# A change to a kernel

A Trainium2 kernel in raw Bass. Each change is traced through the code before it is run; then its result is given, and at the end why.

## The inputs

From the reference program:

~~~python
kernel_name = 'mk_gnn_preln_d1_gnn_r8_98e71b'
_drawn_inputs = setup_inputs
def setup_inputs(seed: int=0):
    np.random.seed(seed)
    _w = jnp.asarray
    def _rec_inputs():
        import jax
        import jax.numpy as jnp
        _gk = jax.random.key(seed)
        x = -0.0005121 + 1.001 * jax.random.normal(jax.random.fold_in(_gk, 1), (12500, 64), jnp.float32)
        _s = jax.random.randint(jax.random.fold_in(_gk, 2), (100000,), 0, 12500, jnp.int32)
        _d = jax.random.randint(jax.random.fold_in(_gk, 3), (100000,), 0, 12500, jnp.int32)
        _loop = jnp.arange(12500, dtype=jnp.int32)
        src = jnp.concatenate([_s, _d, _loop])
        dst = jnp.concatenate([_d, _s, _loop])
        _o = jnp.argsort(dst, stable=True)
        src = src[_o]
        dst = dst[_o]
        edge_weight1 = jax.random.uniform(jax.random.fold_in(_gk, 12), (212500, 1), jnp.float32, 0.0, 0.999999)
        return (x, src, dst, edge_weight1)
    x, src, dst, edge_weight1 = _rec_inputs()
    def _L0_gnn_setup():
        import jax, jax.numpy as jnp
        import numpy as np
        N_NODES = 6250
        N_EDGES = 100000
        NODE_NF = 64
        HIDDEN_NF = 128
        def _linear_params(key, fan_in, fan_out):
            kw, kb = jax.random.split(key)
            bound = 1.0 / np.sqrt(fan_in)
            W = jax.random.uniform(kw, (fan_in, fan_out), minval=-bound, maxval=bound, dtype=jnp.float32)
            b = jax.random.uniform(kb, (fan_out,), minval=-bound, maxval=bound, dtype=jnp.float32)
            return (W, b)
        key = jax.random.key(seed)
        ks = jax.random.split(key, 8)
        h = jax.random.normal(ks[0], (N_NODES, NODE_NF), dtype=jnp.float32)
        row = jax.random.randint(ks[1], (N_EDGES,), 0, N_NODES)
        col = jax.random.randint(ks[2], (N_EDGES,), 0, N_NODES)
        dist = jax.random.uniform(ks[3], (N_EDGES, 1), dtype=jnp.float32)
        eW1, eb1 = _linear_params(ks[4], 2 * NODE_NF + 1, HIDDEN_NF)
        eW2, eb2 = _linear_params(ks[5], HIDDEN_NF, HIDDEN_NF)
        nW1, nb1 = _linear_params(ks[6], HIDDEN_NF + NODE_NF, HIDDEN_NF)
        nW2, nb2 = _linear_params(ks[7], HIDDEN_NF, NODE_NF)
        return {'h': h, 'row': row, 'col': col, 'dist': dist, 'eW1': eW1, 'eb1': eb1, 'eW2': eW2, 'eb2': eb2, 'nW1': nW1, 'nb1': nb1, 'nW2': nW2, 'nb2': nb2}
    _L0_gnn_all = _L0_gnn_setup()
    _L0_gnn_in = {k: v for k, v in _L0_gnn_all.items() if k in ('eW1', 'eb1', 'eW2', 'eb2', 'nW1', 'nb1', 'nW2', 'nb2')}
    del _L0_gnn_all
    return {'x': x, 'src': src, 'dst': dst, 'edge_weight1': edge_weight1, 'L0_gnn_eW1': _L0_gnn_in['eW1'], 'L0_gnn_eb1': _L0_gnn_in['eb1'], 'L0_gnn_eW2': _L0_gnn_in['eW2'], 'L0_gnn_eb2': _L0_gnn_in['eb2'], 'L0_gnn_nW1': _L0_gnn_in['nW1'], 'L0_gnn_nb1': _L0_gnn_in['nb1'], 'L0_gnn_nW2': _L0_gnn_in['nW2'], 'L0_gnn_nb2': _L0_gnn_in['nb2']}
def setup_inputs(seed=0):
    import zlib
    import numpy as np
    out = dict(_drawn_inputs(seed))
    spreads = {}
    factors = {'edge_weight1': 43.543, 'L0_gnn_eb1': 2.706, 'L0_gnn_nb1': 4.602}
    for name, (base, spread) in spreads.items():
        noise = np.random.default_rng([zlib.crc32(name.encode()), seed]).standard_normal(out[name].shape)
        drawn = base * np.exp(spread * noise) if base else spread * noise
        out[name] = jnp.asarray(drawn.astype(out[name].dtype))
    for name, factor in factors.items():
        out[name] = (out[name] * factor).astype(out[name].dtype)
    return out
~~~

## The kernel

This version passes the check below. Parts that the changes do not touch are left out, as marked.

~~~python
import concourse.bass as bass
from concourse import mybir
from contextlib import ExitStack
N, NF, HF = 12500, 64, 128
E = 212500
P = 128
NB = (N + P - 1) // P
NPAD = NB * P
LAST = N - (NB - 1) * P
NBIN = NB + 1
C = 1664
LASTC = E - (P - 1) * C
GC = 4
SC = 32
NS = C // SC
LR = 4
R = 1 << LR
CHB = ((SC * P + NBIN * (R - 1)) // R + NBIN + P - 1) // P
# ... lines 19 to 33 stand in the diff
HC = SC // 2
# ... lines 35 to 38 left out
MARK = 0x4000
# ... lines 40 to 54 stand in the diff
    rows_d = rec_d[0:TRASH, :].rearrange("c (r w) -> (c r) w", w=4)
    q_d = nc.dram_tensor("q_d", (NPAD, HF), fp32).ap()
    hT_d = nc.dram_tensor("hT_d", (NF, NPAD + P), fp32).ap()
    u_d = nc.dram_tensor("u_d", (HF, NPAD), fp32).ap()
    with ExitStack() as ctx:
        def sb(name, shape, dt):
            return ctx.enter_context(nc.sbuf_tensor(name, shape, dt))
        def sem(name):
            return ctx.enter_context(nc.semaphore(name))
        iof = sb("iof", [P, P], fp32)
        iob = sb("iob", [P, P], bf16)
        pidx = sb("pidx", [P, 1], fp32)
        identf = sb("identf", [P, P], fp32)
        identb = sb("identb", [P, P], bf16)
        ones = sb("ones", [P, P], bf16)
# ... lines 70 to 81 stand in the diff
        W1ab = sb("W1ab", [NF, 2, HF], fp32)
        c_bc = sb("c_bc", [P, HF], fp32)
# ... lines 84 to 89 left out
        nb1c = sb("nb1c", [HF, 1], fp32)
# ... lines 91 to 97 left out
        AGG = BIG
# ... lines 99 to 103 left out
        AO = [part(o1 + k * GC * P // 2, GC * P // 2).bitcast(fp16).rearrange("p (c a) -> p c a", a=P) for k in range(4)]
        o1 += 2 * GC * P
        BV = [part(o1 + k * 4 * PW, 4 * PW).bitcast(fp16).rearrange("p (c n) -> p c n", n=PW) for k in range(3)]
# ... lines 107 to 109 left out
        HOT = SC * NBIN
        OHA = part(o1, HOT).bitcast(bf16)
        VTAIL = part(o1 + HOT, NPL * 5 * SC).bitcast(bf16)
        REC = [part(k * CW * 4, CW * 4) for k in range(4)]
# ... lines 114 to 119 stand in the diff
        NH = C // HC
# ... lines 121 to 124 left out
        HD = (NBIN + 15) // 16
# ... lines 126 to 131 left out
        CNT = scratch(HD, NH * 8).bitcast(fp16).rearrange("p (s l) -> p s l", l=16)
# ... lines 133 to 155 left out
        GA = sb("GA", [P, 4 * U * HF], fp32)
        used = [0]
        def ga(shape, dt):
            o, used[0] = used[0], used[0] + shape[1]
            assert used[0] <= 4 * U * HF
            t = GA[:, o:o + shape[1]]
            return t if dt == fp32 else t.bitcast(dt)
# ... lines 163 to 171 left out
        SI = ga([P, NS], fp32)
# ... lines 173 to 178 stand in the diff
        PX = ga([P, 2 * SC], i32)
        MSK = ga([P, NJ], i32)
        BITS = ga([P, CB2], i32)
# ... lines 182 to 220 stand in the diff
            o1 += cols
            assert o1 <= 3584
            return ED[:, o1 - cols:o1]
        SIDE = [ed(R * 4) for k in range(4)]
        XI, SJ, S1, AIX = ed(NS + 1), ed(NS), ed(NS), ed(NS).bitcast(i32)
# ... lines 226 to 232 stand in the diff
        BTt = [ed(2 * P).bitcast(bf16) for k in range(2)]
        assert o1 <= 3072
        SELC = ED[:, CH // 2:CH // 2 + 4 * CW].bitcast(bf16).rearrange("p (c b) -> p c b", b=CW)
        assert CH // 2 + 4 * CW <= CH
        banks = [ctx.enter_context(nc.psum_tensor(f"bk{i}", [P, 512], fp32)) for i in range(8)]
        TRb = banks[4][:, 256:512].bitcast(bf16)
        PZ = [banks[2 + k][:, 0:PW] for k in range(2)]
        DZ = [banks[2 + k][:, PW:PW + 3 * CHB] for k in range(2)]
        XTb = banks[6][:, 256:512].bitcast(bf16)
        TPb = banks[0][:, :].bitcast(bf16)[:, 0:512]
# ... lines 243 to 256 stand in the diff
        NW = 12
        def blocks(g, engine):
# ... lines 259 to 264 stand in the diff
        OFF = 2 * NU + 6
        NSLOT = NR + NU
# ... lines 267 to 270 left out
        when = {x: n for n, x in enumerate(x for x in map(step, range(NSLOT)) if x)}
# ... lines 272 to 283 left out
        def flip_at(t):
            for d in (2, 3):
                if t % 2 == OFF % 2 and bits_at(t - d) is not None:
# ... lines 287 to 293 stand in the diff
                t0 = 24 + 30 * q
# ... lines 295 to 302 left out
        def stage_out(e, q):
            e.wait_ge(s["ht"], 2 * (q + 1))
            e.dma_start(hT_d[:, q * CB * P:(q + 1) * CB * P], HT[q % 2][:, :]).then_inc(s_hq[q % 2], 16)
            if q == NCH - 1:
                e.dma_start(hT_d[:, NPAD:NPAD + P], HT[q % 2][:, 0:P]).then_inc(s_hq[q % 2], 16)
# ... lines 308 to 313 stand in the diff
            w, rows = size(c)
            return t[c * 512:c * 512 + w, :].rearrange("(p j) f -> p (j f)", j=4)
        @block.sync
        def _(e):
# ... lines 318 to 351 left out
            for t in range(32, OFF + 8 * (NS + 2)):
# ... lines 353 to 359 left out
                if (t - OFF - 23) % 8 == 0 and 0 <= q < NS:
                    side(q)
# ... lines 362 to 409 stand in the diff
        def _(e):
            e.memset(SRC[:, LASTC:C], NB * P).then_inc(s["ms"], 1)
            e.memset(DST[:, LASTC:C], 0).then_inc(s["ms"], 1)
            e.memset(TWv[:, LASTC:C], 0.0).then_inc(s["ms"], 1)
# ... lines 414 to 419 left out
            e.memset(onef[:, :], 1.0).then_inc(s["io"], 1)
            e.memset(epsc[:, :], EPS).then_inc(s["ep"], 1)
            iv = INI.rearrange("p (r w) -> p r w", w=4)
            e.memset(INI, 0).then_inc(s["cst"], 1)
            e.wait_ge(s["cst"], 1)
# ... lines 425 to 431 stand in the diff
            e.memset(BITS[:, :], 0).then_inc(s["cst"], 1)
# ... lines 433 to 459 left out
            for v in range(8 * (NS + 2) + 4):
# ... lines 461 to 464 left out
                for q, c in ((v // 8 - 1, v % 8 - 4), (v // 8 - 2, v % 8 + 4)):
                    if 0 <= q < NS and 0 <= c < CHB:
# ... lines 467 to 485 stand in the diff
            def link(ins):
                own[0] += 1
                ins.then_inc(s_v, 1)
                e.wait_ge(s_v, own[0])
# ... lines 490 to 495 left out
            e.tensor_scalar(iw, iw, 13, MARK << 16, ALU.logical_shift_left, ALU.bitwise_or).then_inc(s["ini"], 1)
# ... lines 497 to 594 left out
            def values(n):
# ... lines 596 to 604 left out
                elif n == 3:
                    e.wait_ge(s["ed"], 48)
                    e.tensor_single_scalar(DST, DST, MARK, op=ALU.bitwise_or).then_inc(s["vp"], 1)
                elif n == 4:
                    e.tensor_scalar(T32, TWI, LOW, MARK, ALU.bitwise_and, ALU.bitwise_or).then_inc(s["vp"], 1)
                elif n == 5:
# ... lines 611 to 626 stand in the diff
                link(e.tensor_scalar(dd[:, :], dd[:, :], cl[:, 1:2], None, ALU.mult))
                link(e.scalar_tensor_tensor(out=dl[:, :], in0=SI[:, :], scalar=cl[:, 2:3], in1=dd[:, :],
                                            op0=ALU.mult, op1=ALU.add))
                e.sem_inc(s["df"], 1)
# ... lines 631 to 686 left out
            def indexed(q):
# ... lines 688 to 704 stand in the diff
                X = XC[q % 2]
                nx = sum(16 * (1 + (r == NCH - 1)) for r in range(q % 2, q + 1, 2))
# ... lines 707 to 711 left out
                e.sem_inc(s["xm"], 1)
                if q == NCH - 3:
                    e.memset(X[:, CB - 1, :], 0.0).then_inc(s["ms"], 1)
            def norm2(q, _):
                e.wait_ge(s["rt"], q + 1)
                link(e.reciprocal(st[:, 3, :], st[:, 3, :]))
                e.sem_inc(s["rcp"], 1)
            node = node_steps(((0, 0, norm1), (0, 3, norm2)))
            e.wait_ge(s["zero"], 16 * 16)
            for t in range(NR + OFF + 4):
                v = t - OFF
# ... lines 723 to 729 stand in the diff
                    differences()
                elif 6 <= t <= 18 and t % 2 == 0:
# ... lines 732 to 740 left out
                if v >= 8 and v % 8 == 3:
# ... lines 742 to 749 stand in the diff
            cur = b2_bc
# ... lines 751 to 761 left out
            link(e.memset(AGG[:, 16 * CW:NPAD], 0.0))
# ... lines 763 to 831 stand in the diff
                t = XR[c % 6][0:rows, :]
# ... lines 833 to 852 stand in the diff
            def warm(bank=7):
                e.matmul(banks[bank][:, :], ones[:, :],
                         ones[:, :].rearrange("p (a b) -> p a b", a=1).broadcast_to([P, 4, P]), start=True, stop=True)
            for k in range(20):
                warm()
            ring = (0, 1, 3, 5, 6, 7)
# ... lines 859 to 992 left out
            for t in range(NR + OFF + 4):
# ... lines 994 to 1012 left out
                if 0 <= v < NR:
                    matchrow(v)
# ... lines 1015 to 1030 stand in the diff
                e.wait_ge(s["oh"], g + 1)
                ge(e, s["oT"], g)
                for u in range(tiles(g)):
                    last = e.transpose(TPb[:, u * P:(u + 1) * P], OHb[k][:, u, :], identb[:, :])
                last.then_inc(s["tp"], 1)
            def mB(g, k):
                vs = blocks(g, mybir.EngineType.PE)
                e.wait_ge(s["oT"], g + 1)
                e.wait_ge(s["st"], g + 1)
# ... lines 1040 to 1046 stand in the diff
                last.then_inc(s["z1"], 1)
# ... lines 1048 to 1057 left out
            def mD(g, k):
                e.wait_ge(s["e2"], g + 1)
                e.wait_ge(s["of"], g + 1)
                ge(e, s["ad"], (g - 1) * U + 1)
                for u in range(tiles(g)):
                    last = e.matmul(banks[6 + k % 2][:, u * P:(u + 1) * P], E2[k % 2][:, u * HF:(u + 1) * HF],
                                    OHf[k][:, u, :], start=True, stop=True)
# ... lines 1065 to 1071 stand in the diff
                e.matmul(banks[1][:, 0:P], nW1a[:, :], HU, start=True, stop=True).then_inc(s["um"], 1)
# ... lines 1073 to 1093 left out
                e.wait_ge(s["ad"], (FINAL + c) * U + tiles(FINAL + c) + 1)
# ... lines 1095 to 1129 left out
        def _(e):
# ... lines 1131 to 1231 left out
            def tcopy(g, k):
                e.wait_ge(s["tp"], g + 1)
                ge(e, s["z1"], g - 1)
                n = tiles(g) * P
                e.activation(OHT[k % 2][:, 0:n], TPb[:, 0:n], ACT.Copy).then_inc(s["oT"], 1)
                ge(e, s["ap"], g - 3)
                e.activation(OHf[k][:, 0:tiles(g), :], OHb[k][:, 0:tiles(g), :], ACT.Copy).then_inc(s["of"], 1)
            def silu1(g, k):
                e.wait_ge(s["z1"], g + 1)
                ge(e, s["z2"], g - 1)
                n = tiles(g) * P
                e.activation(E1[k % 2][:, 0:n], banks[2][:, 0:n], ACT.Silu, bias=eb1c[:, :]).then_inc(s["e1"], 1)
            def silu2(g, k):
                e.wait_ge(s["z2"], g + 1)
                ge(e, s["ap"], g - 1)
                n = tiles(g) * HF
                e.activation(E2[k % 2][:, 0:n], banks[4][:, 0:n], ACT.Silu).then_inc(s["e2"], 1)
            def load_h(i):
                e.dma_start(HU, hT_d[:, ds(i * P, P)]).then_inc(s["hl"], 16)
            def node_part(i):
                e.wait_ge(s["um"], i + 1)
# ... lines 1253 to 1304 stand in the diff
    import numpy as _np
# ... lines 1306 to 1317 left out
~~~

## The check

Each version is built for the chip and then run in the instruction-level simulator with its race detector on. The run must end, and the outputs must be finite and agree with the reference within bounds. A version can fail by a data race, a semaphore race, a deadlock, NaN or inf, wrong values, a read of memory that it has not written, or a refusal by the build. The simulator fills memory that was never written with NaN and refuses most reads of bytes that still belong to an earlier tile. The race detector takes semaphore waits and drains, with what follows from them, as order. Queue order serves between TensorE's matmuls and transposes, except in the row-tile case below; on another engine it does not order a compute instruction's write after an earlier compute instruction's read, whatever the distance. It also counts as data races, when nothing orders them, two engines on one PSUM bank and 32-partition quadrant, reads included; two matmuls from different row tiles of one tiling mode into one bank and quadrant; and two Pool instructions in which different Q7 cores both read or both write the same 16 partitions, the cores being counted from each operand's start partition. A wait on an engine's compute instruction covers its earlier compute instructions. Most reads of SBUF or PSUM bytes last written under another tensor's name are refused, padding included.

## Change 1, to the kernel above

~~~diff
--- before.py
+++ after.py
@@ -19,15 +19,24 @@
 CH = CHB * P
 CW = CHB * R
 U = 4
-NG = 440
-NT = NG * U
-TRASH = NT * P // R
+CPT = P // R
+NCK = E // R + NB
+NTL = (NCK + CPT - 1) // CPT
+NV = NTL + NB - 1
+NG = (NV + U - 1) // U
+BT16 = 16
+ND16 = (NTL + BT16 - 1) // BT16
+VR = 224
+NVR = (NV + VR - 1) // VR
+NFR = ((NTL + U - 1) // U + VR - 1) // VR
+RING = 256
+GR = 16
+TRASH = ND16 * BT16 * CPT
 SIDE0 = TRASH + NS * CH
-CPT = P // R
-assert E // R + NB * CPT <= NT * CPT
+assert NV == 1770 and NG == 443 and NTL == 1673
 NFC = N // 512
 LASTF = (N - NFC * 512) // 4
-assert NFC * 512 + 4 * LASTF == N and NG % 8 == 0
+assert NFC * 512 + 4 * LASTF == N
 EPS = 1e-5
 POSB = 13
 ND = 24 - POSB
@@ -40,15 +49,18 @@
 LOW = 0x1FFF
 ROWS = [2 * (j % NJ) + j // NJ for j in range(NBT)]
 CB2 = 16
-FINAL = (E // P + 3) // U
-TAIL = (FINAL + 1) // 8 * 8
 NF2 = NFC + 1
-assert (NG - 1) * U < E // P + NB <= NT and FINAL + NFC == NG - 1
+FINAL = NG - 1 - NFC
+TAIL = FINAL // 8 * 8
+def last_visit(b):
+    return (E // R + b) // CPT + b
+assert all(last_visit(min(4 * c + 3, NB - 1)) // U <= FINAL + c for c in range(NF2))
 def ge(eng, sem, val):
     if not isinstance(val, int) or val > 0:
         eng.wait_ge(sem, val)
 def gnn(nc, x, src, dst, ew, eW1, eb1, eW2, eb2, nW1, nb1, nW2, nb2, out):
     fp32, bf16, i32, fp16 = mybir.dt.float32, mybir.dt.bfloat16, mybir.dt.int32, mybir.dt.float16
+    i16 = mybir.dt.int16
     ALU, ACT, AX = mybir.AluOpType, mybir.ActivationFunctionType, mybir.AxisListType
     ds = bass.ds
     rec_d = nc.dram_tensor("rec_d", (SIDE0 + 4 * P, R * 4), fp32).ap()
@@ -70,12 +82,14 @@
         negb = sb("negb", [P, P], bf16)
         onef = sb("onef", [1, 1], fp32)
         Ls = sb("Ls", [P, P], bf16)
-        LATE = sb("LATE", [P, NT], i32)
+        LATE = sb("LATE", [P, 5 * NVR * VR // U], i32)
         BT = LATE[0:1, :]
+        VT = LATE[64:65, :]
+        FREE = LATE[96:97, :]
         LD = LATE[:, 0:ND * P // 2].bitcast(bf16).rearrange("p (k a) -> p k a", a=P)
         BK = LATE[:, ND * P // 2:(ND * P + C) // 2].bitcast(bf16)
         IO4 = LATE[:, (ND * P + C) // 2:(ND * P + C) // 2 + 2 * NBIN].bitcast(bf16).rearrange("p (b r) -> p b r", r=4)
-        assert (ND * P + C) // 2 + 2 * NBIN <= NT
+        assert (ND * P + C) // 2 + 2 * NBIN <= 5 * NVR * VR // U
         Um = sb("Um", [P, P], bf16)
         NMI = sb("NMI", [P, P], bf16)
         onesf = sb("onesf", [P, P], fp32)
@@ -114,6 +128,18 @@
         assert o1 + HOT + NPL * 5 * SC <= NPAD and 16 * CW <= C
         OHS = sb("OHS", [P, 2 * HOT], bf16)
         OH = [t.rearrange("p (u b r) -> p u b r", r=4, b=NBIN) for t in (OHA, OHS[:, :])]
+        MK = OHS[:, 3072:3072 + NVR * VR]
+        assert 3072 + NVR * VR <= 4864 and 4864 + 1024 <= 2 * HOT
+        oo = 0
+        def late(cols):
+            nonlocal oo
+            oo += 2 * cols
+            assert oo <= 3072
+            return OHS[:, oo - 2 * cols:oo].bitcast(fp32)
+        VM = [late(VR) for k in range(2)]
+        V1, V2 = late(VR // 2).bitcast(bf16), late(VR // 2).bitcast(bf16)
+        V3, VI = late(VR), late(VR).bitcast(i32)
+        WR, SH = late(P), late(P)
         TWv = P3all[:, 0:2 * C].bitcast(fp32)
         TWI = P3all[:, 0:2 * C].bitcast(i32)
         BKN, LO = (P3all[:, a * C:(a + 1) * C] for a in (2, 3))
@@ -173,6 +199,9 @@
         IDX = [ga([P, CHB], i32) for k in range(4)]
         cl = ga([P, 8], fp32)
         cli = ga([P, 1], i32)
+        vt = ga([P, 8], fp32)
+        vti = ga([P, 2], i32)
+        vtb = ga([P, 1], fp32).bitcast(bf16)
         POS = [ga([P, 2 * SC], fp32) for k in range(2)]
         PI = ga([P, 2 * SC], i32)
         PA = ga([P, 2 * SC], i32)
@@ -182,39 +211,42 @@
         SELR = ga([P, GC * P], fp32).bitcast(bf16).rearrange("p (h k a) -> p h k a", h=2, a=P)
         CB = 7
         NCH = NB // CB
-        XC = [sb(f"XC{j}", [P, CB, NF], fp32) for j in range(2)]
-        XM = sb("XM", [P, CB, NF], fp32)
-        SQ = sb("SQ", [P, CB, NF], fp32)
-        H = [sb(f"H{j}", [P, CB, NF], fp32) for j in range(2)]
+        XN = sb("XN", [P, 6 * CB * NF], fp32)
+        XC0, XC1, XM, SQ, H0, H1 = (XN[:, j * CB * NF:(j + 1) * CB * NF].rearrange("p (b f) -> p b f", f=NF)
+                                    for j in range(6))
+        XC, H = [XC0, XC1], [H0, H1]
         st = sb("st", [P, 4, CB], fp32)
         b2s = XM[:, 0:3, :].rearrange("p a f -> p (a f)").bitcast(bf16).rearrange("p (q f) -> p q f", f=HF)
         b2r = SQ[:, 0:2, :].rearrange("p a f -> p (a f)")
-        HT = [sb(f"HT{j}", [NF, CB * P], fp32) for j in range(2)]
+        HTa = [sb(f"HT{j}", [P, CB * P], fp32) for j in range(2)]
+        HT = [t[0:NF, :] for t in HTa]
         QSall = sb("QS", [P, 2 * CB * HF], fp32)
         QS = [QSall[:, j * CB * HF:(j + 1) * CB * HF].rearrange("p (b f) -> p b f", f=HF) for j in range(2)]
         T32 = QSall[:, 0:C].bitcast(i32)
         BG = 4
         RW = [sb(f"RW{k}", [P, BG * U, 4], fp32) for k in range(2)]
-        LI = [sb(f"LI{k}", [P, BG * U], i32) for k in range(2)]
-        EW = [sb(f"EW{k}", [P, BG * U], i32) for k in range(2)]
-        IX = [sb(f"IX{k}", [P, BG * U], i32) for k in range(2)]
+        IX = HTa[1][:, 0:RING].bitcast(i32)
+        EW = HTa[1][:, RING:2 * RING]
+        LI = HTa[1][:, 2 * RING:2 * RING + RING // 2].bitcast(bf16)
         LOWS = [sb(f"LOWS{k}", [P, BG * U], i32) for k in range(2)]
-        G = [GA[:, k * HF:(k + 1) * HF] for k in range(4 * U)]
+        G = [GA[:, k * HF:(k + 1) * HF] for k in range(GR)]
+        GV = [XN[:, 1536 + k * HF:1536 + (k + 1) * HF] for k in range(2 * U)]
+        assert 1536 + 2 * U * HF <= 6 * CB * NF and GR == 4 * U
         OHb = [OHS[:, k * 512:(k + 1) * 512].rearrange("p (u a) -> p u a", a=P) for k in range(4)]
         OHT = [OHS[:, 2048 + k * 512:2048 + (k + 1) * 512] for k in range(2)]
         ED = sb("ED", [P, 8 * 512], fp32)
         OHf = [ED[:, k * 512:(k + 1) * 512].rearrange("p (u a) -> p u a", a=P) for k in range(4)]
         E1 = [ED[:, (4 + k) * 512:(5 + k) * 512] for k in range(2)]
         E2 = [ED[:, (6 + k) * 512:(7 + k) * 512] for k in range(2)]
-        UR = [OHS[:, 3072 + k * 1024:3072 + (k + 1) * 1024].bitcast(fp32) for k in range(3)] + [sb("UR", [P, 512], fp32)]
+        UR = [OHS[:, 4864:5888].bitcast(fp32), HTa[0][:, P:P + 512], sb("UR", [P, 512], fp32)[:, :]]
         F1 = [QSall[:, HF + k * 512:HF + (k + 1) * 512] for k in range(3)]
         OT = [sb(f"OT{k}", [NF, 512], fp32) for k in range(2)]
-        XR = [t[:, 0:4, :].rearrange("p a f -> p (a f)") for t in (XC[0], XC[1], XM, SQ, H[0], H[1])]
+        XR = [XN[:, k * 256:(k + 1) * 256] for k in range(6)]
         IOJ = ED[:, 0:CH // 2].bitcast(fp16)
-        IR = (NT + 15) // 16
+        IR = ND16 * BT16 // 16
         INI = ED[:, 3072:3072 + IR * 4]
         DCI = ED[:, CH:CH + CHB]
-        IOT = ED[:, 3584:3584 + NG]
+        IOT, IO8 = ED[:, 3584:3584 + VR], ED[:, 3584 + VR:3584 + 2 * VR]
         o1 = CH + CHB
         def ed(cols):
             nonlocal o1
@@ -226,7 +258,6 @@
         ee3 = ed(NS * 3 // 2).bitcast(bf16).rearrange("p (s k) -> p s k", k=3)
         lT = ed(NS)
         MM = ed(CH // 2 + 1).bitcast(bf16)
-        MT = ed(256).bitcast(bf16)
         T16 = [ed(SC * CB2 // 2) for k in range(2)]
         T16b = [t.bitcast(bf16).rearrange("p (c j) -> p c j", j=CB2) for t in T16]
         T16i = [t.bitcast(i32).rearrange("p (c j) -> p c j", j=CB2 // 2) for t in T16]
@@ -243,14 +274,14 @@
         HU = HT[0][:, 0:P]
         US = QS[0][:, 0, :]
         names = ("hl um uc us fa es sp bt pk oq sm cs rr hc cst io w ms ed edc o1 f1 cc lb tl tb df dq m mb o2 p2 tt cm bo vw cb tr tc dc da co vp xs x8 xt sl bv a1 so mm dd dr up rec ai sd0 sd1 sd2 sd3 acc ix "
-                 "xm sq h t1 ht pq p1 r1 r2 p2c p3 rcp ep dk qc fin htd qd ini scat0 scat1 scat2 scat3 "
+                 "xm sq h t1 ht pq p1 r1 r2 p2c p3 rcp ep dk qc fin htd qd ini scat0 scat1 scat2 scat3 va vb arr free "
                  "oh st ad tp z1 z2 ap oT of e1 e2 zero var rt hd fz fu ft fc fo fd outs one").split()
         s = {n: sem("s_" + n) for n in names}
         s_x = [sem(f"s_x{j}") for j in range(2)]
         s_hq = [sem(f"s_hq{j}") for j in range(2)]
         s_rec = [sem(f"s_rec{k}") for k in range(2)]
-        s_g = [sem(f"s_g{k}") for k in range(4 * U)]
-        s_fx = [sem(f"s_fx{k}") for k in range(4)]
+        s_g = [sem(f"s_g{k}") for k in range(GR)]
+        s_fx = [sem(f"s_fx{k}") for k in range(3)]
         s_fy = [sem(f"s_fy{k}") for k in range(6)]
         s_out = [sem(f"s_out{k}") for k in range(6)]
         s_v = sem("s_v")
@@ -259,6 +290,12 @@
             return nc.values_load_multi_w_load_instructions(
                 BT[0:1, ds(g * U, U)], engines=[engine], min_val=0, max_val=(NB - 1) * P,
                 skip_runtime_bounds_check_because="BT is clipped to them when it is made")[1]
+        def visits(g):
+            vs = nc.values_load_multi_w_load_instructions(
+                VT[0:1, 5 * g:5 * g + 5], engines=[mybir.EngineType.DVE], min_val=0, max_val=NTL,
+                skip_runtime_bounds_check_because="they are tile numbers, clipped when they are made")[1]
+            return [nc.s_assert_within(v, 0, RING - 1, skip_runtime_bounds_check_because="a tile's place in the ring")
+                    for v in vs[0:U]] + [vs[U] & 2047]
         block = ctx.enter_context(nc.Block())
         NU = 2 * SC // GC
         NR = NS // 2 * NU
@@ -287,7 +324,7 @@
                     return bits_at(t - d)
             return None
         def tiles(g):
-            return E // P + NB - (NG - 1) * U if isinstance(g, int) and g == NG - 1 else U
+            return NV - (NG - 1) * U if isinstance(g, int) and g == NG - 1 else U
         def node_steps(parts):
             at = {}
             for q in range(NCH):
@@ -308,6 +345,9 @@
             e.wait_ge(s["qc"], CB * (q + 1))
             e.dma_start(q_d[q * CB * P:(q + 1) * CB * P, :].rearrange("(b p) f -> p b f", p=P),
                         QS[q % 2][:, :, :]).then_inc(s_hq[q % 2], 16)
+        def tile_groups():
+            return rows_d.rearrange("(g u p) w -> p g u w", p=P, u=BT16)
+        ONSP = NF2 - 6
         def size(c):
             return (512, P) if c < NFC else (4 * LASTF, LASTF)
         def nodes(t, c):
@@ -362,48 +402,24 @@
             for k in range(4):
                 e.wait_ge(s[f"scat{k}"], 16 * CHB * (NS // 4))
             e.wait_ge(s["acc"], 16 * (NS + 1))
-            rg = rows_d.rearrange("(g u p) w -> p g u w", p=P, u=BG * U)
-            def load_rec(i, k):
-                ge(e, s["ix"], i * 2 + (k - 1))
-                e.dma_start(RW[k][:, :, :], rg[:, ds(i * 2 + k, 1), :, :].rearrange("p a u w -> p (a u) w"))\
+            rg = tile_groups()
+            for k in range(2):
+                e.dma_start(RW[k][:, :, :], rg[:, k:k + 1, :, :].rearrange("p a u w -> p (a u) w"))\
                  .then_inc(s_rec[k], 16)
-            for k in range(2):
-                load_rec(0, k)
-            with e.Fori(1, TAIL // (2 * BG)) as i:
-                for k in range(2):
-                    load_rec(i, k)
-            def load_u(c):
-                ge(e, s["fd"], c - 3)
-                w, rows = size(c)
-                e.dma_start(UR[c % 4][:, 0:w], u_d[:, c * 512:c * 512 + w]).then_inc(s_fx[c % 4], 16)
-            def load_nodes(c):
-                if c >= 6:
-                    e.wait_ge(s_out[c % 6], 16 * (c // 6))
-                w, rows = size(c)
-                e.dma_start(XR[c % 6][0:rows, :], nodes(x, c)).then_inc(s_fy[c % 6], 16)
-            def store(c):
+            e.wait_ge(s["bt"], NVR + NFR)
+            last = (NTL - 1) // 4 - 4
+            for t in range(NTL):
+                e.wait_ge(s_g[t % GR], 16 * (t // GR + 1))
+                e.sem_inc(s["arr"], 1)
+                j = t // 4 - 2
+                if t % 4 == 3 and 0 <= j <= last:
+                    f = e.value_load(FREE[0:1, j:j + 1], min_val=1, max_val=NG)
+                    e.wait_ge(s["st"], f)
+                    e.sem_inc(s["free"], 1)
+            for c in range(ONSP, NF2):
                 e.wait_ge(s["fo"], c + 1)
                 w, rows = size(c)
                 e.dma_start(nodes(out, c), XR[c % 6][0:rows, :]).then_inc(s_out[c % 6], 16)
-            left = list(range(TAIL // BG, NG // BG))
-            for b in left[:2]:
-                load_rec(b // 2, b % 2)
-            e.wait_ge(s["us"], 16 * NB)
-            for c in range(4):
-                load_u(c)
-            for c in range(5):
-                load_nodes(c)
-            for b in left[2:5]:
-                load_rec(b // 2, b % 2)
-            for c in range(NF2):
-                if c + 4 < NF2:
-                    load_u(c + 4)
-                if c == 4:
-                    for b in left[5:]:
-                        load_rec(b // 2, b % 2)
-                store(c)
-                if c + 5 < NF2:
-                    load_nodes(c + 5)
             for k in range(6):
                 e.wait_ge(s_out[k], 16 * ((NF2 - 1 - k) // 6 + 1))
         @block.gpsimd
@@ -425,7 +441,8 @@
             e.iota(iv[:, :, 1:2].bitcast(i32), pattern=[[1, IR], [0, 1]], base=0, channel_multiplier=97,
                    allow_small_or_imprecise_dtypes=True).then_inc(s["io"], 1)
             for t, pat, b0, cm in ((SI[:, :], [[CH, NS]], TRASH, 0), (DCI, [[P, CHB]], 0, 1),
-                                   (SJ, [[0, NS // 4], [P, 4]], SIDE0, 1), (IOT, [[1, NG]], 0, 0), (IOJ, [[1, CH]], 0, 0), (IO4[:, :, :], [[1, NBIN], [0, 4]], 0, 0)):
+                                   (SJ, [[0, NS // 4], [P, 4]], SIDE0, 1), (IOT, [[1, VR]], 0, 0), (IOJ, [[1, CH]], 0, 0), (IO4[:, :, :], [[1, NBIN], [0, 4]], 0, 0),
+                                   (IO8, [[CPT, VR]], 0, 0)):
                 e.iota(t, pattern=pat, base=b0, channel_multiplier=cm,
                        allow_small_or_imprecise_dtypes=True).then_inc(s["io"], 1)
             e.memset(PWR, 0.0).then_inc(s["cst"], 1)
@@ -467,19 +484,15 @@
                         scatter(q, c)
             e.wait_ge(s_hq[0], 32 * (NCH // 2))
             e.wait_ge(s_hq[1], 32 * (NCH // 2) + 16)
-            def gather(g):
-                k = g % 4
-                for u in range(tiles(g)):
-                    if u == 0:
-                        ge(e, s["z1"], g - 3)
-                    if u == 2 and g + 1 < NG and (g + 1) % BG == 0:
-                        e.wait_ge(s["ix"], (g + 1) // BG + 1)
-                    e.indirect_dma_start(G[k % 4 * U + u], None, q_d,
-                                         bass.IndirectOffsetOnAxis(ap=IX[g // BG % 2][:, k * U + u:k * U + u + 1], axis=0))\
-                     .then_inc(s_g[k % 4 * U + u], 16)
             e.wait_ge(s["ix"], 1)
-            for g in range(NG):
-                gather(g)
+            for t in range(NTL):
+                if t % 4 == 0 and t >= GR:
+                    e.wait_ge(s["free"], t // 4 - 3)
+                if t % BT16 == BT16 - 2 and t // BT16 + 1 < ND16:
+                    e.wait_ge(s["ix"], t // BT16 + 2)
+                e.indirect_dma_start(G[t % GR], None, q_d,
+                                     bass.IndirectOffsetOnAxis(ap=IX[:, t % RING:t % RING + 1], axis=0))\
+                 .then_inc(s_g[t % GR], 16)
         @block.vector
         def _(e):
             own = [0]
@@ -611,16 +624,13 @@
                     link(e.tensor_scalar(TWI, TWI, 13, LOW, ALU.logical_shift_right, ALU.bitwise_and))
                 else:
                     e.tensor_single_scalar(TWI, TWI, MARK, op=ALU.bitwise_or).then_inc(s["vp"], 1)
-            def block_tiles():
-                link(e.tensor_scalar(cli[:, :], XI[:, NS:NS + 1], float(CPT), None, ALU.add))
-                link(e.tensor_single_scalar(cli[:, :], cli[:, :], 7 - LR, op=ALU.arith_shift_right))
-                link(e.tensor_scalar(cl[:, 4:5], cli[:, :], cl[:, 1:2], None, ALU.mult))
+            def block_chunks():
+                link(e.scalar_tensor_tensor(out=cl[:, 4:5], in0=XI[:, NS:NS + 1], scalar=1.0, in1=cl[:, 1:2],
+                                            op0=ALU.add, op1=ALU.mult))
                 e.sem_inc(s["tl"], 1)
             def addresses():
                 e.wait_ge(s["tb"], 1)
                 link(e.tensor_copy(cl[:, 5:6], banks[4][:, 0:1]))
-                link(e.tensor_tensor(cl[:, 6:7], cl[:, 5:6], cl[:, 4:5], ALU.add))
-                link(e.tensor_scalar(cl[:, 5:6], cl[:, 5:6], float(CPT), None, ALU.mult))
                 link(e.tensor_scalar(dd[:, :], XI[:, 0:NS], cl[:, 5:6], None, ALU.add))
                 e.tensor_copy(AIX, dd[:, :]).then_inc(s["ai"], 1)
                 link(e.tensor_tensor(dd[:, :], dd[:, :], lbT[:, :], ALU.subtract))
@@ -688,17 +698,54 @@
                 e.wait_ge(s["up"], q + 1)
                 e.scalar_tensor_tensor(out=IDX[q % 4][:, :], in0=dsum[:, :], scalar=1.0, in1=DCI,
                                        op0=ALU.mult, op1=ALU.add).then_inc(s["dr"], 1)
-            def tile_blocks(k, half):
-                if half == 0:
-                    if k:
-                        link(e.tensor_scalar(cl[:, 6:7], cl[:, 6:7], -float(NG), None, ALU.add))
-                    e.tensor_scalar(MT[0:NB, 0:NG], IOT[0:NB, :],
-                                    cl[0:NB, 6:7], None, ALU.is_ge).then_inc(s["m"], 1)
-                else:
-                    e.wait_ge(s["mb"], k + 1)
-                    link(e.tensor_scalar(BT[0:1, k * NG:(k + 1) * NG], banks[0][0:1, 0:NG],
-                                         float(NB - 1), float(HF), ALU.min, ALU.mult))
-                    e.sem_inc(s["bt"], 1)
+            FT, STR, VS, WX, WY, FS, RC = (vt[:, k:k + 1] for k in range(7))
+            def visit_starts():
+                link(e.tensor_copy(vti[:, 0:1], cl[:, 5:6]))
+                link(e.tensor_single_scalar(vti[:, 1:2], vti[:, 0:1], 7 - LR, op=ALU.arith_shift_right))
+                link(e.tensor_copy(FT, vti[:, 1:2]))
+                link(e.scalar_tensor_tensor(out=STR, in0=FT, scalar=float(CPT), in1=cl[:, 5:6],
+                                            op0=ALU.mult, op1=ALU.is_lt))
+                e.tensor_copy(vtb[:, 0:1], STR)
+                link(e.tensor_scalar(SH, iof[:, :], cl[:, 0:1], None, ALU.is_equal))
+                e.sem_inc(s["va"], 1)
+            def visit_weights():
+                e.wait_ge(s["vb"], 1)
+                e.scalar_tensor_tensor(out=VS, in0=banks[0][:, 0:1], scalar=FT, in1=STR, op0=ALU.add, op1=ALU.add)
+                e.scalar_tensor_tensor(out=WX, in0=STR, scalar=float(CPT), in1=banks[0][:, 1:2], op0=ALU.mult, op1=ALU.add)
+                e.scalar_tensor_tensor(out=WY, in0=STR, scalar=float(CPT), in1=cl[:, 4:5], op0=ALU.mult, op1=ALU.add)
+                e.tensor_scalar(FS, FT, -3.0, 0.25, ALU.add, ALU.mult)
+                e.tensor_copy(RC, cl[:, 3:4])
+                e.tensor_scalar(WR[:, 0:32], pidx[:, 0:1].broadcast_to([P, 32]), 1.0, float(HF), ALU.is_ge, ALU.mult)
+                link(e.tensor_copy(WR[:, 32:P], STR.broadcast_to([P, 96])))
+                reached_visits(0)
+            def reached_visits(k):
+                first = VS if k < NVR else FS
+                e.tensor_scalar(VM[k % 2][0:NB, :], IOT[0:NB, :], first[0:NB, :], None, ALU.is_ge).then_inc(s["m"], 1)
+                link(e.tensor_scalar(first, first, -float(VR), None, ALU.add))
+            def visit_tables(k):
+                e.wait_ge(s["mb"], k + 1)
+                o = k * VR
+                e.scalar_tensor_tensor(out=V1, in0=IO8, scalar=RC, in1=banks[1][:, 0:VR], op0=ALU.add, op1=ALU.is_ge)
+                link(e.scalar_tensor_tensor(out=V2, in0=IO8, scalar=RC, in1=banks[1][:, VR:2 * VR],
+                                            op0=ALU.add, op1=ALU.is_lt))
+                e.tensor_tensor(MK[:, o:o + VR], V1, V2, ALU.mult)
+                e.tensor_copy(BT[0:1, o:o + VR], banks[0][0:1, 0:VR])
+                link(e.scalar_tensor_tensor(out=V3[64:65, :], in0=banks[0][64:65, 0:VR], scalar=-1.0,
+                                            in1=IOT[64:65, :], op0=ALU.mult, op1=ALU.add))
+                link(e.tensor_scalar(VI[64:65, :], V3[64:65, :], float(o), float(NTL - 1), ALU.add, ALU.min))
+                to = VT[0:1, 5 * (o // U):5 * ((o + VR) // U)].rearrange("p (g k) -> p g k", k=U + 1)
+                of = VI[64:65, :].rearrange("p (g k) -> p g k", k=U)
+                e.tensor_single_scalar(to[:, :, 0:U], of, RING - 1, op=ALU.bitwise_and)
+                e.tensor_scalar(to[:, :, U:U + 1], of[:, :, U - 1:U], 1.0, None, ALU.add)
+                link(e.tensor_scalar(RC, RC, float(CPT * VR), None, ALU.add))
+                e.sem_inc(s["bt"], 1)
+            def free_tables(k):
+                e.wait_ge(s["mb"], NVR + k + 1)
+                link(e.scalar_tensor_tensor(out=V3[96:97, :], in0=IOT[96:97, :], scalar=float(U),
+                                            in1=banks[0][96:97, 0:VR], op0=ALU.mult, op1=ALU.add))
+                link(e.tensor_scalar(VI[96:97, :], V3[96:97, :], float(U * VR * k + 7), None, ALU.add))
+                link(e.tensor_single_scalar(FREE[0:1, k * VR:(k + 1) * VR], VI[96:97, :], 2, op=ALU.arith_shift_right))
+                e.sem_inc(s["bt"], 1)
             def bc(t):
                 return t.rearrange("p (b f) -> p b f", f=1).broadcast_to([P, CB, NF])
             def norm1(q, _):
@@ -723,7 +770,7 @@
                 if t < NSLOT and step(t):
                     ranks(*step(t))
                 if t == 0:
-                    block_tiles()
+                    block_chunks()
                 elif t == 2:
                     addresses()
                 elif t == 4:
@@ -742,8 +789,19 @@
                     indexed(v // 8 - 1)
                 if 0 <= v < NR and v % 8 == 1:
                     reached(v // 8)
-                if NSLOT < t <= NSLOT + 12 and (t - NSLOT - 1) % 3 < 2:
-                    tile_blocks((t - NSLOT - 1) // 3, (t - NSLOT - 1) % 3)
+                if t == NSLOT + 1:
+                    e.wait_ge(s["io"], 13)
+                    visit_starts()
+                elif t == NSLOT + 3:
+                    visit_weights()
+                elif t >= NSLOT + 5 and (t - NSLOT - 5) % 2 == 0 and (t - NSLOT - 5) // 2 < NVR + NFR:
+                    k = (t - NSLOT - 5) // 2
+                    if k + 1 < NVR + NFR:
+                        reached_visits(k + 1)
+                    if k < NVR:
+                        visit_tables(k)
+                    else:
+                        free_tables(k - NVR)
                 for f, q, b in node.get(t, ()):
                     f(q, b)
             e.wait_ge(s["w"], 16 * 11)
@@ -763,69 +821,55 @@
             for k in range(4):
                 e.wait_ge(s[f"scat{k}"], 16 * CHB * (NS // 4))
             e.memset(AGG[:, 0:16 * CW], 0.0).then_inc(s["ad"], 1)
-            def decode(j, k, n, used=None):
+            def decode(j):
+                k, o = j % 2, j % GR * BT16
                 raw = RW[k].bitcast(i32)
-                e.wait_ge(s_rec[k], n * 16 + 16)
-                if used is not None:
-                    e.wait_ge(s["oh"], used)
-                    e.wait_ge(s["st"], used)
+                half = RW[k].rearrange("p u w -> p (u w)").bitcast(i16).rearrange("p (u w) -> p u w", w=8)
+                e.wait_ge(s_rec[k], 16 * (j // 2 + 1))
                 e.tensor_scalar(LOWS[k][:, :], raw[:, :, 2], 13, LOW, ALU.logical_shift_right, ALU.bitwise_and)\
                  .then_inc(s["dk"], 1)
-                e.tensor_scalar(LI[k][:, :], raw[:, :, 0], 19, 19, ALU.logical_shift_right, ALU.logical_shift_left)
+                e.tensor_single_scalar(LI[:, o:o + BT16].bitcast(i16), half[:, :, 1], 0x7FF8, op=ALU.bitwise_and)
                 e.wait_ge(s["dk"], j * 2 + 1)
                 e.scalar_tensor_tensor(out=LOWS[k][:, :], in0=raw[:, :, 3], scalar=LOW << 13, in1=LOWS[k][:, :],
                                        op0=ALU.bitwise_and, op1=ALU.bitwise_or).then_inc(s["dk"], 1)
-                e.tensor_scalar(IX[k][:, :], raw[:, :, 1], 13, MARK - 1, ALU.logical_shift_right, ALU.bitwise_and)
+                e.tensor_scalar(IX[:, o:o + BT16], raw[:, :, 1], 13, MARK - 1, ALU.logical_shift_right, ALU.bitwise_and)
                 e.wait_ge(s["dk"], j * 2 + 2)
-                e.scalar_tensor_tensor(out=EW[k][:, :], in0=raw[:, :, 0], scalar=13, in1=LOWS[k][:, :],
+                e.scalar_tensor_tensor(out=EW[:, o:o + BT16].bitcast(i32), in0=raw[:, :, 0], scalar=13, in1=LOWS[k][:, :],
                                        op0=ALU.logical_shift_left, op1=ALU.bitwise_or).then_inc(s["ix"], 1)
-            def build(g, k, j=None):
-                if j is not None:
-                    e.wait_ge(s["ix"], j + 1)
+            def build(g, lo):
+                if g % BG == 0:
+                    e.wait_ge(s["ix"], min(ND16, g // BG + 1))
                 ge(e, s["tp"], g - 3)
                 ge(e, s["of"], g - 3)
-                li = LI[k // BG][:, :].bitcast(fp32)
                 for u in range(tiles(g)):
-                    w = k % BG * U + u
-                    ins = e.tensor_scalar(OHb[k % 4][:, u, :], iob[:, :], li[:, w:w + 1], None, ALU.is_equal)
+                    v = g * U + u
+                    ins = e.tensor_scalar(OHb[g % 4][:, u, :], iob[:, :], LI[:, ds(lo[u], 1)], MK[:, v:v + 1],
+                                          ALU.is_equal, ALU.mult)
                 ins.then_inc(s["oh"], 1)
-            def weigh(i, k):
-                ew = EW[k // BG][:, :].bitcast(fp32)
-                for u in range(tiles(i * 8 + k)):
-                    w = k % BG * U + u
-                    e.wait_ge(s_g[k % 4 * U + u], i * 32 + (k // 4 * 16 + 16))
-                    ins = e.scalar_tensor_tensor(out=G[k % 4 * U + u], in0=c_bc[:, :], scalar=ew[:, w:w + 1],
-                                                 in1=G[k % 4 * U + u], op0=ALU.mult, op1=ALU.add)
+            def weigh(g, lo):
+                ge(e, s["z1"], g - 1)
+                e.wait_ge(s["arr"], lo[U])
+                for u in range(tiles(g)):
+                    ins = e.scalar_tensor_tensor(out=GV[g % 2 * U + u], in0=c_bc[:, :], scalar=EW[:, ds(lo[u], 1)],
+                                                 in1=GA[:, ds(lo[u] % GR * HF, HF)], op0=ALU.mult, op1=ALU.add)
                 ins.then_inc(s["st"], 1)
-            def add(g, k):
+            def add(g, at):
                 e.wait_ge(s["ap"], g + 1)
-                vs = blocks(g, mybir.EngineType.DVE)
-                for u, v in enumerate(vs[0:tiles(g)]):
+                for u in range(tiles(g)):
                     e.wait_ge(s["ad"], g * U + (u + 1))
-                    e.tensor_tensor(AGG[:, ds(v, P)], banks[6 + k % 2][:, u * P:(u + 1) * P],
-                                    AGG[:, ds(v, P)], ALU.add).then_inc(s["ad"], 1)
-            decode(0, 0, 0)
-            decode(1, 1, 0)
-            build(0, 0, 0)
-            for k in range(8):
-                build(k + 1, (k + 1) % 8, (k + 1) // BG if (k + 1) % BG == 0 else None)
-                weigh(0, k)
-                if k >= 2:
-                    add(k - 2, k % 4)
-                if k % BG == BG - 1:
-                    decode(2 + k // BG, k // BG, 1, k + 1)
-            with e.Fori(1, TAIL // 8) as i:
-                for k in range(8):
-                    build(i * 8 + (k + 1), (k + 1) % 8, i * 2 + (k + 1) // BG if (k + 1) % BG == 0 else None)
-                    weigh(i, k)
-                    add(i * 8 + (k - 2), k % 4)
-                    if k % BG == BG - 1:
-                        decode(i * 2 + (2 + k // BG), k // BG, i + 1, i * 8 + (k + 1))
+                    e.tensor_tensor(AGG[:, ds(at[u], P)], banks[6 + g % 2][:, u * P:(u + 1) * P],
+                                    AGG[:, ds(at[u], P)], ALU.add).then_inc(s["ad"], 1)
+            e.wait_ge(s["t1"], NCH)
+            e.wait_ge(s_hq[1], 32 * (NCH // 2) + 16)
+            decode(0)
+            decode(1)
+            now = visits(0)
+            build(0, now)
             def hidden(c):
                 w, rows = size(c)
                 e.wait_ge(s["fz"], c + 1)
-                e.wait_ge(s_fx[c % 4], 16 * (c // 4 + 1))
-                u = UR[c % 4][:, 0:w]
+                e.wait_ge(s_fx[c % 3], 16 * (c // 3 + 1))
+                u = UR[c % 3][:, 0:w]
                 e.tensor_tensor(u, banks[1][:, 0:w], u, ALU.add).then_inc(s["fa"], 1)
             def finish(c):
                 w, rows = size(c)
@@ -833,20 +877,22 @@
                 e.wait_ge(s_fy[c % 6], 16 * (c // 6 + 1))
                 e.wait_ge(s["ft"], c + 1)
                 e.tensor_tensor(t, banks[5][0:rows, 0:4 * NF], t, ALU.add).then_inc(s["fo"], 1)
-            for g in range(TAIL, FINAL + NF2 + 6):
+            for g in range(FINAL + NF2 + 6):
                 c = g - FINAL
                 if 0 <= c - 4 < NF2:
                     hidden(c - 4)
+                then = visits(g + 1) if g + 1 < NG else None
                 if g + 1 < NG:
-                    build(g + 1, (g + 1) % 8, (g + 1) // BG if (g + 1) % BG == 0 else None)
+                    build(g + 1, then)
                 if g < NG:
-                    weigh(g // 8, g % 8)
-                if g - 2 < NG:
-                    add(g - 2, (g - 2) % 4)
-                if g % BG == BG - 1 and g // BG + 2 < NG // BG:
-                    decode(g // BG + 2, g // BG % 2, g // (2 * BG) + 1, g + 1)
+                    weigh(g, now)
+                if 0 <= g - 2 < NG:
+                    add(g - 2, blocks(g - 2, mybir.EngineType.DVE))
+                if g % BG == BG - 1 and g // BG + 2 < ND16:
+                    decode(g // BG + 2)
                 if 0 <= c - 6 < NF2:
                     finish(c - 6)
+                now = then
         @block.tensor
         def _(e):
             e.wait_ge(s["io"], 5)
@@ -1015,16 +1061,24 @@
                 if t == NSLOT:
                     e.wait_ge(s["tt"], len(when))
                 if v - 2 < NR and t >= NSLOT:
-                    warm(1)
-                    warm(1)
+                    for k in range(4):
+                        e.matmul(banks[0][:, 256:512], ones[:, :],
+                                 ones[:, :].rearrange("p (a b) -> p a b", a=1).broadcast_to([P, 2, P]), start=True, stop=True)
                 if 0 <= v - 2 < NR and (v - 2) % 8 == 7:
                     chunks((v - 2) // 8)
-                if NSLOT < t <= NSLOT + 12 and (t - NSLOT - 1) % 3 == 0:
-                    k = (t - NSLOT - 1) // 3
+                if t == NSLOT + 2:
+                    e.wait_ge(s["va"], 1)
+                    e.matmul(banks[0][:, 0:1], Ls[0:NB, :], vtb[0:NB, 0:1], start=True, stop=True)
+                    e.matmul(banks[0][:, 1:2], SH[0:NB, :], cl[0:NB, 4:5], start=True, stop=True).then_inc(s["vb"], 1)
+                elif t >= NSLOT + 4 and (t - NSLOT - 4) % 2 == 0 and (t - NSLOT - 4) // 2 < NVR + NFR:
+                    k = (t - NSLOT - 4) // 2
                     e.wait_ge(s["m"], k + 1)
-                    e.matmul(banks[0][0:1, 0:NG], ones[0:NB, 0:1],
-                             MT[0:NB, 0:NG],
-                             start=True, stop=True).then_inc(s["mb"], 1)
+                    ge(e, s["bt"], k)
+                    m = VM[k % 2][0:NB, :]
+                    if k < NVR:
+                        for j, w in enumerate((vt[0:NB, 3:4], vt[0:NB, 4:5])):
+                            e.matmul(banks[1][:, j * VR:(j + 1) * VR], w.broadcast_to([NB, P]), m, start=True, stop=True)
+                    e.matmul(banks[0][:, 0:VR], WR[0:NB, :], m, start=True, stop=True).then_inc(s["mb"], 1)
                 for f, q, b in node.get(t, ()):
                     f(q, b)
             def mA(g, k):
@@ -1040,7 +1094,7 @@
                 ge(e, s["e1"], g)
                 for u, v in enumerate(vs[0:tiles(g)]):
                     z = banks[2][:, u * P:(u + 1) * P]
-                    e.matmul(z, G[k * U + u], identf[:, :], is_transpose=True, start=True, stop=False)
+                    e.matmul(z, GV[k % 2 * U + u], identf[:, :], is_transpose=True, start=True, stop=False)
                     for q in range(3):
                         last = e.matmul(z, P3[q][:, ds(v, HF)], OHT[k % 2][:, u * P:(u + 1) * P],
                                         start=False, stop=(q == 2))
@@ -1065,7 +1119,7 @@
                 last.then_inc(s["ap"], 1)
             e.wait_ge(s["p3"], NB)
             e.wait_ge(s["qc"], NB)
-            e.wait_ge(s["bt"], 4)
+            e.wait_ge(s["bt"], NVR + NFR)
             def node_part(i):
                 e.wait_ge(s["hl"], i * 16 + 16)
                 ge(e, s["uc"], i)
@@ -1253,52 +1307,66 @@
                 ge(e, s["us"], i * 16)
                 e.activation(US, banks[1][:, 0:P], ACT.Copy).then_inc(s["uc"], 1)
                 e.wait_ge(s["uc"], i + 1)
-                e.dma_start(u_d[:, ds(i * P, P)], US).then_inc(s["us"], 16)
+                e.dma_start(u_d[:, i * P:(i + 1) * P], US).then_inc(s["us"], 16)
                 load_h(i + 1)
+            rg = tile_groups()
+            def load_rec(j):
+                e.wait_ge(s["ix"], j - 1)
+                e.dma_start(RW[j % 2][:, :, :], rg[:, j:j + 1, :, :].rearrange("p a u w -> p (a u) w"))\
+                 .then_inc(s_rec[j % 2], 16)
+            def load_u(c):
+                ge(e, s["fd"], c - 2)
+                w, rows = size(c)
+                e.dma_start(UR[c % 3][:, 0:w], u_d[:, c * 512:c * 512 + w]).then_inc(s_fx[c % 3], 16)
+            def load_nodes(c):
+                if c >= 6:
+                    e.wait_ge(s_out[c % 6], 16 * (c // 6))
+                w, rows = size(c)
+                e.dma_start(XR[c % 6][0:rows, :], nodes(x, c)).then_inc(s_fy[c % 6], 16)
+            def store(c):
+                e.wait_ge(s["fo"], c + 1)
+                w, rows = size(c)
+                e.dma_start(nodes(out, c), XR[c % 6][0:rows, :]).then_inc(s_out[c % 6], 16)
             e.wait_ge(s["w"], 16 * 11)
             e.wait_ge(s_hq[0], 32 * (NCH // 2))
             e.wait_ge(s_hq[1], 32 * (NCH // 2) + 16)
             load_h(0)
-            for k in range(4):
-                tcopy(k, k)
-                if k:
-                    silu2(k - 1, k - 1)
-                silu1(k, k)
-                if k == 0:
-                    node_part(0)
-            for lo, hi in ((1, NB), (NB, TAIL // 4)):
-                with e.Fori(lo, hi) as i:
-                    for k in range(4):
-                        g = i * 4 + k
-                        tcopy(g, k)
-                        silu2(i * 4 + (k - 1), (k - 1) % 4)
-                        silu1(g, k)
-                        if k == 0 and hi == NB:
-                            node_part(i)
-            e.wait_ge(s["hl"], 16 * (NB + 1))
-            e.wait_ge(s["us"], 16 * NB)
+            load_rec(2)
             def silu3(c):
                 w, rows = size(c)
                 e.wait_ge(s["fa"], c + 1)
                 ge(e, s["fu"], c - 2)
-                e.activation(F1[c % 3][:, 0:w], UR[c % 4][:, 0:w], ACT.Silu, bias=nb1c[:, :]).then_inc(s["fd"], 1)
+                e.activation(F1[c % 3][:, 0:w], UR[c % 3][:, 0:w], ACT.Silu, bias=nb1c[:, :]).then_inc(s["fd"], 1)
             def columns(c):
                 w, rows = size(c)
                 e.wait_ge(s["fu"], c + 1)
                 ge(e, s["ft"], c - 1)
                 e.activation(OT[c % 2][:, 0:w], banks[3][0:NF, 0:w], ACT.Identity, bias=nb2c[:, :]).then_inc(s["fc"], 1)
-            for g in range(TAIL, FINAL + NF2 + 5):
+            for g in range(FINAL + NF2 + 7):
                 c = g - FINAL
                 if g < NG:
                     tcopy(g, g % 4)
-                if g - 1 < NG:
+                if 0 <= g - 1 < NG:
                     silu2(g - 1, (g - 1) % 4)
                 if g < NG:
                     silu1(g, g % 4)
+                if g % 4 == 0 and g // 4 < NB:
+                    node_part(g // 4)
+                if g % 4 == 1 and g // 4 + 3 < ND16:
+                    load_rec(g // 4 + 3)
+                if c == 0:
+                    e.wait_ge(s["hl"], 16 * (NB + 1))
+                    e.wait_ge(s["us"], 16 * NB)
+                if 0 <= c - 2 < NF2:
+                    load_u(c - 2)
+                if 0 <= c - 3 < NF2:
+                    load_nodes(c - 3)
                 if 0 <= c - 4 < NF2:
                     silu3(c - 4)
                 if 0 <= c - 5 < NF2:
                     columns(c - 5)
+                if 0 <= c - 7 < ONSP:
+                    store(c - 7)
 _INS = ["x", "src", "dst", "edge_weight1", "L0_gnn_eW1", "L0_gnn_eb1", "L0_gnn_eW2", "L0_gnn_eb2",
         "L0_gnn_nW1", "L0_gnn_nb1", "L0_gnn_nW2", "L0_gnn_nb2"]
 def kernel(**inputs):
~~~

### Trace

1. The hunks in order.
- Constants: NCK, NTL, NV, NG, ND16, NVR, NFR, RING, GR, TRASH, FINAL and TAIL replace the fixed 440 groups.
- LATE widens and gains VT (partition 64) and FREE (partition 96).
- OHS gains MK, VM, V1, V2, V3, VI, WR and SH. GA gains vt, vti and vtb.
- XC, XM, SQ and H merge into XN. HT becomes HTa with 128 partitions. IX, EW and LI become 256-entry rings in HTa[1]. G has 16 slots, and GV is new in XN. UR drops to three buffers and MT goes.
- New semaphores are va, vb, arr and free; s_fx shrinks to 3. `visits` and `tile_groups` are new.
- SP now counts gather arrivals and frees. Pool gathers once per tile.
- DVE computes visit starts, weights and tables, and has new `decode`, `build`, `weigh` and `add`.
- PE replaces `warm(1)` with four matmuls into `banks[0][:, 256:512]`, adds matmuls into banks[0] and banks[1], and feeds mB from GV.
- ACT takes over the u and node DMAs and most record and output DMAs, all unrolled.

2. Constants. NB = 98 and NCK = 13281 + 98 = 13379. NTL = ceil(13379/8) = 1673, NV = 1770, NG = 443. ND16 = 105, NVR = 8, NFR = ceil(419/224) = 2. The assert on these numbers holds. LATE has 5*1792/4 = 2240 columns; BT uses 1792, VT 2240 and FREE 448. All fit.

3. OHS layout. `late` takes 448 + 448 for VM, 224 + 224 for V1 and V2, 448 + 448 for V3 and VI, and 256 + 256 for WR and SH: 2752 bf16 columns, under 3072. MK ends at 4864 and UR[0] at 5888, under 2*HOT = 6336. These share the OHS tensor name, so no foreign-name read arises. The order of SH's write against PE's last read of OH[1] depends on left-out lines.

4. XN has 6*7*64 = 2688 columns. XR ends at 1536 and GV at 2560. DVE waits `s["t1"] >= NCH` and `s_hq[1]` before using the rings and GV, which covers the transposes out of H and the DMA out of HT[1]. XR and GV do not overlap.

5. Ring of gathers: can it deadlock? Tile t waits for `free >= t//4 - 3` when t is a multiple of 4 and at least 16. SP raises free number j at t = 4j+11. For t = 16 one free is needed, given after arrival 11, which is among the 16 initial gathers, and after SP's wait on `st`. The last gather group, t//4 = 418, needs 415 frees; SP gives j = 0..414, which is 415. Each `s_g[t % GR]` wait sits at 16*(t//16+1), and its next increment needs a later SP step, so different increments cannot meet the same wait. The counts of arrivals and frees close; SP's `st` wait before each free is not traced here.

6. Decode pace. Decode j = g//4+2 runs after `weigh(g)`; a group adds at most four tiles, so group g reads tiles up to 4g+3 and block g//4. `build` waits `ix >= g//4+1`. Pool's t = 14 waits ix ≥ 2, which `decode(1)` gives before the loop. `load_rec(j)` waits ix ≥ j-1, meaning decode j-2 has read RW[j%2]. These close. The two pointer scalars of `build`, LI and MK, are both bf16, as the Trainium skill's VectorE page requires of two [P, 1] scalars.

7. GV reuse. `weigh(g)` waits `z1 >= g-1`; GV[g%2] was last read by mB(g-2), which is the (g-1)th z1. That covers the write.

8. Table schedule. NR = 26*16 = 416, NU = 16, NSLOT = 432, OFF = 38; the loops run t = 0..457. PE runs table round k at t = 436+2k, for k = 0..9, ending at t = 454. DVE handles round k at t = 437+2k, ending at 455. Every round fits.

9. What is in banks[0] at that time? PE's last matmul of each round is `e.matmul(banks[0][:, 0:VR], WR..., m, ...)` with `.then_inc(s["mb"], 1)`. DVE then waits `mb >= k+1` and reads `banks[0][0:1, 0:VR]` and `banks[0][64:65, 0:VR]`; in free rounds it reads `banks[0][96:97, 0:VR]`. The next round's table matmul is held by `ge(e, s["bt"], k)`, which follows those reads.

10. Is every PE write to bank 0 held by that wait? The filler is issued under `if v - 2 < NR and t >= NSLOT`, so for t = 432..455, four times per slot, into `banks[0][:, 256:512]` on all 128 partitions. Nothing in that block waits. It also stands before the `bt` wait within each even slot.

11. By hand at k = 0. PE issues the table matmul at t = 436 and raises mb to 1. At t = 437 it issues four fillers into bank 0, and at t = 438 four more before it waits for `bt >= 1`. DVE is released by mb = 1 and reads bank 0 in quadrants 0 and 2 while those fillers may write it. Columns 0:224 and 256:512 differ, but both lie in one 2 KiB bank, and the Trainium skill's PSUM page says a collision goes by bank and quadrant, disjoint columns included.

12. Could `matchrow(v)`, which precedes the filler, order them by its own waits? Its body is left out. At PE slot 437 it would have to wait for DVE work issued after `visit_tables(0)`, which is near the end of DVE's slot 437. The last round avoids that question: at t = 455, v = 417, so `0 <= v < NR` fails and `matchrow` is not called. The filler condition 415 < 416 holds. PE raises mb to 10 at t = 454 and then issues fillers at t = 455, while `free_tables(1)` reads `banks[0][96:97, 0:VR]` on the strength of mb = 10. Lines 994 to 1012 and the node steps are left out, but the printed lines give no wait between them.

13. The same holds for the starts: vb is raised at t = 434, fillers follow at 435, and `visit_weights` reads `banks[0][:, 0:1]` and `banks[0][:, 1:2]` across all quadrants. The replaced code sent its filler to bank 1 and kept bank 0 for the DVE read, so this conflict is new. Data in columns 0:224 is not overwritten: a start flag clears written-bits of the bank, not data. So values would survive, and the fault is the bank conflict itself.

14. Weighing. Ring, free and decode counts close, and no deadlock or uninitialised read appears. The open fault is PE's unguarded filler writes to bank 0 against DVE reads of that bank, repeated in every table round. The forecast is a race report for that PSUM bank; only waits in unseen lines could prevent it.

Verdict before the run: it fails with a data race (chance of passing: 14 in 100).

### Result

The version failed with a data race.

~~~text
PsumBankConflict: PSUM bank conflict (core 0): DVE READ(bk0) and the earlier PE WRITE(bk0) both use PSUM bank 0, partitions 0-31, and nothing orders them: the earlier instruction is PE instruction #4764 and engine DVE is only synchronized with PE instructions through #4753.
Prior Instruction I-88857 :  PE Matmult out=[dt.float32@bk0_set+256:[[512, 128], [1, 256]]] in=[dt.bfloat16@ones_set:[[128, 128], [0, 2], [1, 128]], dt.bfloat16@ones_set:[[128, 128], [1, 128]]] start_tensor_calc=True stop_tensor_calc=True tile_size=(128, 128) tile_position=(0, 0) 
Current Instruction I-17924 : DVE TensorScalarPtr wait:S[s_vb]>=1 out=[dt.float32@GA_set+547:[[2048, 128], [1, 1]]] in=[dt.float32@bk0_set:[[512, 128], [1, 1]], dt.float32@GA_set+545:[[2048, 128], [1, 1]], dt.float32@GA_set+546:[[2048, 128], [1, 1]]] op0=AluOpType.add reverse0=False op1=AluOpType.add reverse1=False apply_transpose=False is_tensor_scalar_addr=False is_scalar_tensor_tensor=True is_tensor_tensor_scan=False negate_second_output=False 
  Fil
~~~

## Trying a fix

Step 13: DVE I-17924, released by s_vb, reads bk0; PE I-88857 (#4764), a 256:512 filler, lies beyond #4753. Fillers belong between DVE's release wait and the next result matmul. Also, `reached_visits` rewrites `first` straight after reading it, without a wait.

~~~diff
--- before.py
+++ after.py
@@ -722,4 +722,5 @@
                 first = VS if k < NVR else FS
                 e.tensor_scalar(VM[k % 2][0:NB, :], IOT[0:NB, :], first[0:NB, :], None, ALU.is_ge).then_inc(s["m"], 1)
+                e.wait_ge(s["m"], k + 1)
                 link(e.tensor_scalar(first, first, -float(VR), None, ALU.add))
             def visit_tables(k):
@@ -900,4 +901,8 @@
                 e.matmul(banks[bank][:, :], ones[:, :],
                          ones[:, :].rearrange("p (a b) -> p a b", a=1).broadcast_to([P, 4, P]), start=True, stop=True)
+            def filler():
+                for k in range(8):
+                    e.matmul(banks[0][:, 256:512], ones[:, :],
+                             ones[:, :].rearrange("p (a b) -> p a b", a=1).broadcast_to([P, 2, P]), start=True, stop=True)
             for k in range(20):
                 warm()
@@ -1061,12 +1066,9 @@
                 if t == NSLOT:
                     e.wait_ge(s["tt"], len(when))
-                if v - 2 < NR and t >= NSLOT:
-                    for k in range(4):
-                        e.matmul(banks[0][:, 256:512], ones[:, :],
-                                 ones[:, :].rearrange("p (a b) -> p a b", a=1).broadcast_to([P, 2, P]), start=True, stop=True)
                 if 0 <= v - 2 < NR and (v - 2) % 8 == 7:
                     chunks((v - 2) // 8)
                 if t == NSLOT + 2:
                     e.wait_ge(s["va"], 1)
+                    filler()
                     e.matmul(banks[0][:, 0:1], Ls[0:NB, :], vtb[0:NB, 0:1], start=True, stop=True)
                     e.matmul(banks[0][:, 1:2], SH[0:NB, :], cl[0:NB, 4:5], start=True, stop=True).then_inc(s["vb"], 1)
@@ -1075,4 +1077,5 @@
                     e.wait_ge(s["m"], k + 1)
                     ge(e, s["bt"], k)
+                    filler()
                     m = VM[k % 2][0:NB, :]
                     if k < NVR:
~~~

Each filler now follows va, m or bt, hence DVE's previous bank 0 reads, and precedes the matmul that raises vb or mb, hence the next reads. No semaphore count changes, and DVE waits only for its own m increment. The first run stopped before the tables, so rings, dynamic slices, free counts and left-out users of OHS or banks 0 and 1 remain untested; that is the larger risk. Chance of passing: 66 in 100.

The patched version passed the check.

The pass confirms that fillers placed after `va`, or after `m` and `bt`, and before the result matmuls cure the bank conflict, though the patched version was not run on a chip. The burst grows from four to eight per place, 88 fillers instead of 96, and PE issues none in the odd slots or at t = 432. The added `m` wait in `reached_visits` follows the check's rule on a write after a read, but no run tested it alone.

## Why change 1 failed

The rule that decides the case stands in the check and on the PSUM page: two engines may not use one bank and 32-partition quadrant without order, whatever the columns. Before the change `warm(1)` kept the filler in bank 1, which DVE did not read in the printed lines of those slots, and the table matmul into bank 0 waited for `m`. The visit-table rounds now read both banks, so a filler in either of them has to be ordered by waits.

On a chip the PSUM page says such an overlap raises PSUM_COLLISION and mostly returns wrong data to the reader. Whether the two meet in time there is not run.

The trace in hindsight. Step 13 decided it: it names the pair that the message reports; steps 10 and 11 find the same fault in the table rounds. False: step 13's "So values would survive". The stored columns are indeed not overwritten, but the PSUM page says colliding reads mostly return wrong data, so the values that DVE reads on a chip need not survive. Step 12 leaned on left-out lines for `matchrow`; the message settles the `vb` pair only. Step 3's doubt about SH against OH[1] brought no report when the patched version ran to its end, with no line changed for it; the order must come from lines left out. The trace did not mention that `reached_visits` reads `first` and then writes it with no wait between.

To carry over. When filler or warm-up matmuls move to another PSUM bank, list every other engine's read or write of that bank in the quadrants that the filler writes, and find the wait that orders each filler before or after it; disjoint columns of one bank do not separate them.
